# A change to a kernel

A Trainium2 kernel in Tile for eight cores. Each change is traced through the code before it is run; then its result is given, and at the end why.

## The inputs

From the reference program:

~~~python
kernel_name = 'mk_xattn_ffn_d2_seqx_r8_916309'
~~~

The reference program's inputs, by name, type and shape, before any split over the cores:

~~~text
x: bfloat16 [32, 64, 128]
ctx_1024: bfloat16 [32, 64, 128]
L0_xattn_Wq: bfloat16 [128, 128]
L0_xattn_bq: bfloat16 [128]
L0_xattn_Wk: bfloat16 [128, 128]
L0_xattn_bk: bfloat16 [128]
L0_xattn_Wv: bfloat16 [128, 128]
L0_xattn_bv: bfloat16 [128]
L0_xattn_Wo: bfloat16 [128, 128]
L0_xattn_bo: bfloat16 [128]
L0_ffn_w_gate: bfloat16 [128, 8]
L0_ffn_w_g: bfloat16 [8, 128, 176]
L0_ffn_w_u: bfloat16 [8, 128, 176]
L0_ffn_w_d: bfloat16 [8, 176, 128]
L1_xattn_Wq: bfloat16 [128, 128]
L1_xattn_bq: bfloat16 [128]
L1_xattn_Wk: bfloat16 [128, 128]
L1_xattn_bk: bfloat16 [128]
L1_xattn_Wv: bfloat16 [128, 128]
L1_xattn_bv: bfloat16 [128]
L1_xattn_Wo: bfloat16 [128, 128]
L1_xattn_bo: bfloat16 [128]
L1_ffn_gate_w: bfloat16 [128, 8]
L1_ffn_W1: bfloat16 [8, 128, 512]
L1_ffn_b1: bfloat16 [8, 512]
L1_ffn_W2: bfloat16 [8, 512, 128]
L1_ffn_b2: bfloat16 [8, 128]
~~~

## The kernel

This version passes the check below. Lines that stand in the diff are not repeated here, as marked.

~~~python
# ... lines 1 to 3 stand in the diff
ACT = mybir.ActivationFunctionType
ALU = mybir.AluOpType
AX = mybir.AxisListType
BF = mybir.dt.bfloat16
F16 = mybir.dt.float16
F32 = mybir.dt.float32
U32 = mybir.dt.uint32
EPS = 1e-5
def input_shard_spec():
    eight = ("core_a", "core_b", "hbm")
    return {"x": (eight, None, None), "ctx_1024": (eight, None, None)}
def _consts():
    p = np.arange(128)
    ident = np.eye(128, dtype=np.float16)
    mv = np.zeros((128, 2, 32), np.float16)
# ... lines 19 to 322 stand in the diff
~~~

## The check

Each version is built for the chip and then run in the instruction-level simulator with its race detector on. The run must end, and the outputs must be finite and agree with the reference within bounds. A version can fail by a data race, a semaphore race, a deadlock, NaN or inf, wrong values, a read of memory that it has not written, or a refusal by the build. The simulator fills memory that was never written with NaN and refuses most reads of bytes that still belong to an earlier tile. Tile gives a tile its slot at its first write; tiles of one tag take their slots in the order in which the code first writes them, while other ready work may be reordered; a deadlock over slots is found when the kernel is built.

## Change 1, to the kernel above

~~~diff
--- before.py
+++ after.py
@@ -1,3 +1,4 @@
+import contextlib
 import numpy as np
 import concourse.bass as bass
 from concourse import mybir
@@ -19,304 +20,314 @@
     for i in range(2):
         for c in range(32):
             mv[:, i, c] = (c // 8) == 2 * i + p // 64
-    c16 = np.concatenate([ident, mv.reshape(128, 64)], axis=1)
-    m4 = np.zeros((128, 4), np.float32)
+    m4 = np.zeros((128, 4), np.float16)
     for j in range(4):
-        m4[:, j] = ((p // 8) % 4 == j) / np.sqrt(8.0)
-    iota = np.tile(np.arange(8, dtype=np.float32), (128, 1))
-    c32 = np.concatenate([m4, iota, np.eye(128, dtype=np.float32)], axis=1)
-    return np.ascontiguousarray(c16), np.ascontiguousarray(c32)
+        m4[:, j] = (p // 8) % 4 == j
+    return np.ascontiguousarray(np.concatenate([ident, mv.reshape(128, 64), m4], axis=1))
 def kernel(tc, ins, outs):
     nc = tc.nc
-    c16_np, c32_np = _consts()
-    c16_d = nc.inline_tensor(c16_np, name="c16")
-    c32_d = nc.inline_tensor(c32_np, name="c32")
+    c16_d = nc.inline_tensor(_consts(), name="c16")
     out = outs[0]
     NC0, NC1 = 11, 32
-    import contextlib
+    RS8 = float(1.0 / np.sqrt(8.0))
     with contextlib.ExitStack() as es:
         cp = es.enter_context(tc.sbuf_pool(name="cp", bufs=1))
         wk = es.enter_context(tc.sbuf_pool(name="wk", bufs=2))
-        hp_ = es.enter_context(tc.sbuf_pool(name="hp", bufs=3))
+        hp_ = es.enter_context(tc.sbuf_pool(name="hp", bufs=4))
         pres = es.enter_context(tc.psum_pool(name="pres", bufs=1))
-        pmisc = es.enter_context(tc.psum_pool(name="pmisc", bufs=1))
+        big_ = es.enter_context(tc.psum_pool(name="pbig", bufs=6))
+        def big(shape, dt, name):
+            return big_.tile(shape, dt, name=name, tag="big")
+        nc.scalar.preload_act_table_set("natural_log_exp_and_others")
         x_sb = cp.tile([128, 2, 128], BF, name="x_sb")
         ctx_sb = cp.tile([128, 2, 128], BF, name="ctx_sb")
-        c16 = cp.tile([128, 192], F16, name="c16t")
-        c32 = cp.tile([128, 140], F32, name="c32t")
+        c16 = cp.tile([128, 196], F16, name="c16t")
         wn = [cp.tile([128, 4, 128], BF, name=f"wn{l}") for l in range(2)]
-        tokview = lambda a: a.rearrange("b s d -> (b s) d").rearrange("(t p) d -> p t d", p=128)
-        nc.sync.dma_start(out=x_sb[:], in_=tokview(ins["x"]))
-        nc.scalar.dma_start(out=c16[:], in_=c16_d[:, :])
-        nc.sync.dma_start(out=ctx_sb[:], in_=tokview(ins["ctx_1024"]))
-        for l in range(2):
-            for i, n in enumerate(("Wk", "Wq", "Wv", "Wo")):
-                nc.sync.dma_start(out=wn[l][:, i, :], in_=ins[f"L{l}_xattn_{n}"][:, :])
-            if l == 0:
-                nc.scalar.dma_start(out=c32[:], in_=c32_d[:, :])
-        vec = cp.tile([128, 6], BF, name="vec")
+        vec = [cp.tile([128, 3], BF, name=f"vec{l}") for l in range(2)]
         rows = [cp.tile([1, 128], BF, name=f"bo{l}") for l in range(2)]
-        with nc.allow_non_contiguous_dma(reason="bias columns"):
-            for l in range(2):
-                for i, n in enumerate(("bk", "bq", "bv")):
-                    nc.scalar.dma_start(out=vec[:, 3 * l + i:3 * l + i + 1],
-                                        in_=ins[f"L{l}_xattn_{n}"].rearrange("(p o) -> p o", o=1))
-                nc.scalar.dma_start(out=rows[l][:], in_=ins[f"L{l}_xattn_bo"].rearrange("(o d) -> o d", o=1))
         wgate = [cp.tile([128, 8], BF, name=f"wgate{l}") for l in range(2)]
-        nc.scalar.dma_start(out=wgate[0][:], in_=ins["L0_ffn_w_gate"][:, :])
-        nc.scalar.dma_start(out=wgate[1][:], in_=ins["L1_ffn_gate_w"][:, :])
         gbc = cp.tile([128, 8], BF, name="gbc")
-        nc.scalar.dma_start(out=gbc[:], in_=ins["L1_ffn_gate_w"][127:128, :].to_broadcast([128, 8]))
         wg = cp.tile([128, 8, 176], BF, name="wg")
         wu = cp.tile([128, 8, 176], BF, name="wu")
         wd = cp.tile([128, NC0, 128], BF, name="wd")
-        nc.sync.dma_start(out=wg[:], in_=ins["L0_ffn_w_g"].rearrange("e d m -> d e m"))
-        nc.sync.dma_start(out=wu[:], in_=ins["L0_ffn_w_u"].rearrange("e d m -> d e m"))
-        nc.sync.dma_start(out=wd[:], in_=ins["L0_ffn_w_d"].rearrange("e m d -> (e m) d").rearrange("(p c) d -> p c d", p=128))
         w1 = cp.tile([128, 8, 512], BF, name="w1")
         w1b = cp.tile([128, 8, 512], BF, name="w1b")
         w1e = cp.tile([128, 8, 512], BF, name="w1e")
         w2 = cp.tile([128, NC1, 128], BF, name="w2")
-        b2r = cp.tile([128, 128], BF, name="b2r")
+        b2s = cp.tile([128, 128], BF, name="b2s")
+        nc.gpsimd.memset(b2s[:], 0.0)
+        ones_row = cp.tile([1, 128], BF, name="ones_row")
+        nc.gpsimd.memset(ones_row[:], 1.0)
+        mhalf = cp.tile([128, 1], F32, name="mhalf")
+        nc.gpsimd.memset(mhalf[:], -0.5)
+        tokview = lambda a: a.rearrange("b s d -> (b s) d").rearrange("(t p) d -> p t d", p=128)
+        ld = nc.sync.dma_start
+        def ld_w(l, i, n):
+            ld(out=wn[l][:, i, :], in_=ins[f"L{l}_xattn_{n}"][:, :])
+        def ld_v(l, i, n):
+            with nc.allow_non_contiguous_dma(reason="bias column"):
+                ld(out=vec[l][:, i:i + 1], in_=ins[f"L{l}_xattn_{n}"].rearrange("(p o) -> p o", o=1))
+        ld(out=x_sb[:], in_=tokview(ins["x"]))
+        ld(out=c16[:], in_=c16_d[:, :])
+        ld(out=ctx_sb[:], in_=tokview(ins["ctx_1024"]))
+        ld_w(0, 0, "Wk")
+        ld_w(0, 1, "Wq")
+        ld_v(0, 0, "bk")
+        ld_v(0, 1, "bq")
+        ld_w(0, 2, "Wv")
+        ld_w(0, 3, "Wo")
+        ld(out=wgate[0][:], in_=ins["L0_ffn_w_gate"][:, :])
+        ld(out=wg[:], in_=ins["L0_ffn_w_g"].rearrange("e d m -> d e m"))
+        ld_v(0, 2, "bv")
+        ld(out=rows[0][:], in_=ins["L0_xattn_bo"].rearrange("(o d) -> o d", o=1))
+        ld(out=wu[:], in_=ins["L0_ffn_w_u"].rearrange("e d m -> d e m"))
+        ld(out=wd[:], in_=ins["L0_ffn_w_d"].rearrange("e m d -> (e m) d").rearrange("(p c) d -> p c d", p=128))
+        for i, n in enumerate(("Wk", "Wq", "Wv", "Wo")):
+            ld_w(1, i, n)
+        for i, n in enumerate(("bk", "bq", "bv")):
+            ld_v(1, i, n)
+        ld(out=rows[1][:], in_=ins["L1_xattn_bo"].rearrange("(o d) -> o d", o=1))
         W1 = ins["L1_ffn_W1"]
-        nc.sync.dma_start(out=w1[:], in_=W1.rearrange("e d f -> d e f"))
-        for e in range(8):
-            nc.sync.dma_start(out=w1b[:, e, :], in_=W1[e, 127:128, :].to_broadcast([128, 512]))
-        nc.sync.dma_start(out=w1e[127:128, :, :], in_=ins["L1_ffn_b1"].rearrange("(o e) f -> o e f", o=1))
-        nc.sync.dma_start(out=w2[:], in_=ins["L1_ffn_W2"].rearrange("e m d -> (e m) d").rearrange("(p c) d -> p c d", p=128))
-        for e in range(8):
-            nc.sync.dma_start(out=b2r[16 * e:16 * e + 16, :], in_=ins["L1_ffn_b2"][e:e + 1, :].to_broadcast([16, 128]))
+        for q in range(2):
+            ld(out=w1[:, 4 * q:4 * q + 4, :], in_=W1[4 * q:4 * q + 4].rearrange("e d f -> d e f"))
+            ld(out=w1b[:, 4 * q:4 * q + 4, :],
+               in_=W1[4 * q:4 * q + 4, 127:128, :].rearrange("e o f -> o e f").to_broadcast([128, 4, 512]))
+        ld(out=w1e[127:128, :, :], in_=ins["L1_ffn_b1"].rearrange("(o e) f -> o e f", o=1))
+        ld(out=wgate[1][:], in_=ins["L1_ffn_gate_w"][:, :])
+        ld(out=gbc[:], in_=ins["L1_ffn_gate_w"][127:128, :].to_broadcast([128, 8]))
+        ld(out=b2s[0:128:16, :], in_=ins["L1_ffn_b2"][:, :])
+        ld(out=w2[:], in_=ins["L1_ffn_W2"].rearrange("e m d -> (e m) d").rearrange("(p c) d -> p c d", p=128))
         ident = c16[:, 0:128]
         mv = c16[:, 128:192].rearrange("p (i c) -> p i c", i=2)
-        m4 = c32[:, 0:4]
-        iota = c32[:, 4:12]
-        id32 = c32[:, 12:140]
-        ones_row = cp.tile([1, 128], BF, name="ones_row")
-        nc.vector.memset(ones_row[:], 1.0)
-        b2s = cp.tile([128, 128], BF, name="b2s")
-        nc.gpsimd.tensor_scalar(out=b2s[:], in0=b2r[:], scalar1=1.0 / 16.0, scalar2=1.0, op0=ALU.mult, op1=ALU.mult)
-        for q in range(4):
-            nc.gpsimd.tensor_sub(out=w1e[0:127, 2 * q:2 * q + 2, :], in0=w1[0:127, 2 * q:2 * q + 2, :],
-                                 in1=w1b[0:127, 2 * q:2 * q + 2, :])
-        wgf = [cp.tile([128, 8], F32, name=f"wgf{l}") for l in range(2)]
-        nc.gpsimd.tensor_copy(out=wgf[0][:], in_=wgate[0][:])
-        nc.gpsimd.tensor_sub(out=wgf[1][:], in0=wgate[1][:], in1=gbc[:])
-        vecf = cp.tile([128, 6], F32, name="vecf")
-        nc.vector.tensor_copy(out=vecf[:], in_=vec[:])
-        xres = pres.tile([128, 2, 256], F32, name="xres")
+        m4 = cp.tile([128, 4], F32, name="m4")
+        nc.vector.tensor_copy(out=m4[:], in_=c16[:, 192:196])
+        id32 = cp.tile([128, 128], F32, name="id32")
+        nc.gpsimd.tensor_copy(out=id32[:], in_=ident)
+        v4 = [cp.tile([128, 16, 2, 32], F16, name=f"v4_{l}") for l in range(2)]
+        for l in range(2):
+            nc.gpsimd.memset(v4[l][:], 0.0)
+        k4 = [cp.tile([128, 4, 4, 64], F16, name=f"k4_{l}") for l in range(2)]
+        wT = [cp.tile([128, 4, 128], BF, name=f"wT{l}") for l in range(2)]
+        vecf = [cp.tile([128, 2], F32, name=f"vecf{l}") for l in range(2)]
+        bkm = [cp.tile([128, 4], F32, name=f"bkm{l}") for l in range(2)]
+        for l in range(2):
+            nc.gpsimd.tensor_copy(out=vecf[l][:], in_=vec[l][:, 0:2])
+            nc.gpsimd.tensor_scalar(out=bkm[l][:], in0=m4[:], scalar1=vecf[l][:, 0:1], scalar2=1.0,
+                                    op0=ALU.mult, op1=ALU.mult)
+        xres = [pres.tile([128, 512], F32, name=f"xres{t}") for t in range(2)]
         def res(t):
-            return xres[:, t, 0:128]
+            return xres[t][:, 0:128]
         def acc(t, lhsT, rhs, start=False):
             nc.tensor.matmul(res(t), lhsT=lhsT, rhs=rhs, start=start, stop=True, skip_group_check=True)
-        for t in range(2):
-            acc(t, ident, x_sb[:, t, :], start=(t == 0))
         def layernorm(src, xn, ncol):
-            st = wk.tile([128, 2, 6], F32, name="st")
-            ag = wk.tile([128, 2, 2], F32, name="ag")
-            rstd = wk.tile([128, 2], F32, name="rstd")
-            lnv = wk.tile([128, 2], F32, name="lnv")
-            for t in range(2):
-                nc.vector.bn_stats(out=st[:, t, :], in_=src(t))
-            for t in range(2):
-                nc.vector.bn_aggr(out=ag[:, t, :], in_=st[:, t, :])
-            ve = wk.tile([128, 2], F32, name="ve")
-            nc.vector.tensor_scalar_add(out=ve[:], in0=ag[:, :, 1], scalar1=EPS)
-            nc.scalar.activation(out=lnv[:], in_=ve[:], func=ACT.Ln)
-            nc.scalar.activation(out=rstd[:], in_=lnv[:], func=ACT.Exp, scale=-0.5)
-            for t in range(2):
-                nc.vector.tensor_scalar(out=xn[:, t, 0:ncol], in0=src(t)[:, 0:ncol], scalar1=ag[:, t, 0:1],
-                                        scalar2=rstd[:, t:t + 1], op0=ALU.subtract, op1=ALU.mult)
-        def kv_prep(l, pool, tag):
-            wT = cp.tile([128, 4, 128], BF, name=f"wT{l}")
-            pw = pool.tile([128, 4, 128], F32, name="pw", tag=tag)
-            for i in range(4):
-                nc.tensor.matmul(pw[:, i, :], lhsT=wn[l][:, i, :], rhs=ident, start=True, stop=True)
-            nc.vector.tensor_copy(out=wT[:], in_=pw[:])
-            pk = pool.tile([128, 256], F32, name="pk", tag=tag)
-            nc.tensor.matmul(pk[:], lhsT=wT[:, 0, :], rhs=ctxT[:], start=True, stop=True)
-            k4 = cp.tile([128, 4, 4, 64], F16, name=f"k4_{l}")
+            st = wk.tile([128, 6], F32, name="st")
+            ag = wk.tile([128, 2], F32, name="ag")
+            rstd = wk.tile([128, 1], F32, name="rstd")
+            nc.vector.bn_stats(out=st[:], in_=src)
+            nc.vector.bn_aggr(out=ag[:], in_=st[:])
+            ve = wk.tile([128, 1], F32, name="ve")
+            nc.vector.tensor_scalar_add(out=ve[:], in0=ag[:, 1:2], scalar1=EPS)
+            nc.gpsimd.tensor_tensor(out=rstd[:], in0=ve[:], in1=mhalf[:], op=ALU.pow)
+            nc.vector.tensor_scalar(out=xn[:, 0:ncol], in0=src[:, 0:ncol], scalar1=ag[:, 0:1], scalar2=rstd[:],
+                                    op0=ALU.subtract, op1=ALU.mult)
+        def w_prep(l, a, eng):
+            pw = big([128, 2, 128], F32, "pw")
+            for i in range(2):
+                nc.tensor.matmul(pw[:, i, :], lhsT=wn[l][:, 2 * a + i, :], rhs=ident, start=True, stop=True)
+            eng(out=wT[l][:, 2 * a:2 * a + 2, :], in_=pw[:])
+        def k_prep(l, engs):
+            pk = big([128, 256], F32, "pk")
+            nc.tensor.matmul(pk[:], lhsT=wT[l][:, 0, :], rhs=ctxT[:], start=True, stop=True)
+            pkv = pk[:].rearrange("p (b k) -> p b k", b=4)
             for j in range(4):
-                nc.vector.tensor_scalar(out=k4[:, :, j, :], in0=pk[:].rearrange("p (b k) -> p b k", b=4),
-                                        scalar1=vecf[:, 3 * l:3 * l + 1], scalar2=m4[:, j:j + 1],
-                                        op0=ALU.add, op1=ALU.mult)
-            pv = pool.tile([128, 4, 128], F32, name="pv", tag=tag)
+                if engs[j] == "A":
+                    nc.scalar.activation(out=k4[l][:, :, j, :], in_=pkv, func=ACT.Identity, scale=m4[:, j:j + 1],
+                                         bias=bkm[l][:, j:j + 1])
+                else:
+                    nc.vector.tensor_scalar(out=k4[l][:, :, j, :], in0=pkv, scalar1=m4[:, j:j + 1],
+                                            scalar2=bkm[l][:, j:j + 1], op0=ALU.mult, op1=ALU.add)
+        def v_prep(l, engs):
+            pv = big([128, 4, 128], F32, "pv")
             for b in range(4):
-                nc.tensor.matmul(pv[:, b, :], lhsT=ctxT2[:, b, :, :], rhs=wT[:, 2, :], start=True, stop=True)
-            v4 = cp.tile([128, 16, 2, 32], F16, name=f"v4_{l}")
-            nc.vector.tensor_tensor(out=v4[:], in0=pv[:].rearrange("p b (g c) -> p (b g) c", g=4).unsqueeze(2).to_broadcast([128, 16, 2, 32]),
-                                    in1=mv.unsqueeze(1).to_broadcast([128, 16, 2, 32]), op=ALU.mult)
-            return wT, k4, v4
-        def attention(l, src, wT, k4, v4, big):
-            xn = wk.tile([128, 2, 128], F16, name="xn")
+                nc.tensor.matmul(pv[:, b, :], lhsT=ctxT2[:, b, :, :], rhs=wT[l][:, 2, :], start=True, stop=True)
+            for i in range(2):
+                for u in range(2):
+                    c = 8 * (2 * i + u)
+                    eng = nc.scalar.copy if engs[2 * i + u] == "A" else nc.vector.tensor_copy
+                    eng(out=v4[l][64 * u:64 * u + 64, :, i, c:c + 8],
+                        in_=pv[64 * u:64 * u + 64].rearrange("p b (g c) -> p (b g) c", g=4)[:, :, c:c + 8])
+        def attention(l, t, src):
+            xn = wk.tile([128, 128], F16, name="xn")
             layernorm(src, xn, 128)
-            pt = big.tile([128, 2, 128], F16, name="pt", tag="big")
-            for t in range(2):
-                nc.tensor.transpose(pt[:, t, :], xn[:, t, :], ident)
-            xnT = wk.tile([128, 256], F16, name="xnT")
-            nc.vector.tensor_copy(out=xnT[:], in_=pt[:].rearrange("p t d -> p (t d)"))
-            pq = big.tile([128, 256], F32, name="pq", tag="big")
-            nc.tensor.matmul(pq[:], lhsT=wT[:, 1, :], rhs=xnT[:], start=True, stop=True)
-            qT = wk.tile([128, 256], F16, name="qT")
-            nc.vector.tensor_scalar_add(out=qT[:], in0=pq[:], scalar1=vecf[:, 3 * l + 1:3 * l + 2])
-            S = [big.tile([128, 2, 4, 64], F32, name="S", tag="big") for g in range(4)]
-            for g in range(4):
-                for b in range(4):
-                    P, b2 = b // 2, b % 2
-                    nc.tensor.matmul(S[g][64 * b2:64 * b2 + 64, P, :, :], lhsT=qT[32 * g:32 * g + 32, 64 * b:64 * b + 64],
-                                     rhs=k4[32 * g:32 * g + 32, b, :, :], start=True, stop=True)
-            nm = wk.tile([128, 4, 2, 4], F16, name="nm")
-            p = wk.tile([128, 8, 256], F16, name="p")
-            for g in range(4):
-                nc.vector.tensor_reduce(out=nm[:, g, :, :], in_=S[g][:], axis=AX.X, op=ALU.max, negate=True)
-                ST = big.tile([128, 2, 256], F32, name="ST", tag="big")
+            pt = big([128, 128], F16, "pt")
+            nc.tensor.transpose(pt[:], xn[:], ident)
+            xnT = wk.tile([128, 128], F16, name="xnTa")
+            nc.vector.tensor_copy(out=xnT[:], in_=pt[:])
+            pq = big([128, 128], F32, "pq")
+            nc.tensor.matmul(pq[:], lhsT=wT[l][:, 1, :], rhs=xnT[:], start=True, stop=True)
+            qT = wk.tile([128, 128], F16, name="qT")
+            nc.vector.tensor_scalar_add(out=qT[:], in0=pq[:], scalar1=vecf[l][:, 1:2])
+            nm = wk.tile([128, 2, 8], F16, name="nm")
+            p = wk.tile([128, 8, 128], F16, name="p")
+            for gp in range(2):
+                S = big([128, 2, 4, 64], F32, "S")
+                for g2 in range(2):
+                    g = 2 * gp + g2
+                    for b2 in range(2):
+                        nc.tensor.matmul(S[64 * b2:64 * b2 + 64, g2, :, :],
+                                         lhsT=qT[32 * g:32 * g + 32, 64 * b2:64 * b2 + 64],
+                                         rhs=k4[l][32 * g:32 * g + 32, 2 * t + b2, :, :], start=True, stop=True)
+                nc.vector.tensor_reduce(out=nm[:, gp, :], in_=S[:].rearrange("p g j k -> p (g j) k"), axis=AX.X,
+                                        op=ALU.max, negate=True)
+                ST = big([128, 2, 2, 128], F32, "ST")
                 first = True
-                for i in range(2):
-                    for b in range(4):
-                        nc.tensor.matmul(ST[:, i, 64 * b:64 * b + 64], lhsT=k4[32 * g:32 * g + 32, b, 2 * i:2 * i + 2, :],
-                                         rhs=qT[32 * g:32 * g + 32, 64 * b:64 * b + 64], start=first, stop=False,
-                                         skip_group_check=True)
-                        first = False
-                for i in range(2):
-                    for P in range(2):
+                for g2 in range(2):
+                    g = 2 * gp + g2
+                    for i in range(2):
+                        for b2 in range(2):
+                            nc.tensor.matmul(ST[:, g2, i, 64 * b2:64 * b2 + 64],
+                                             lhsT=k4[l][32 * g:32 * g + 32, 2 * t + b2, 2 * i:2 * i + 2, :],
+                                             rhs=qT[32 * g:32 * g + 32, 64 * b2:64 * b2 + 64], start=first, stop=False,
+                                             skip_group_check=True)
+                            first = False
+                for g2 in range(2):
+                    for i in range(2):
                         for u in range(2):
-                            nc.tensor.matmul(ST[64 * u:64 * u + 64, i, 128 * P:128 * P + 128],
-                                             lhsT=nm[:, g, P, 2 * i + u:2 * i + u + 1].to_broadcast([128, 64]),
+                            c = 4 * g2 + 2 * i + u
+                            nc.tensor.matmul(ST[64 * u:64 * u + 64, g2, i, :],
+                                             lhsT=nm[:, gp, c:c + 1].to_broadcast([128, 64]),
                                              rhs=ident, start=False, stop=True, skip_group_check=True)
-                nc.scalar.activation(out=p[:, 2 * g:2 * g + 2, :], in_=ST[:], func=ACT.Exp)
-            od = big.tile([128, 2, 256], F32, name="od", tag="big")
+                nc.scalar.activation(out=p[:, 4 * gp:4 * gp + 4, :], in_=ST[:].rearrange("p g i q -> p (g i) q"),
+                                     func=ACT.Exp, scale=RS8)
+            od = big([128, 2, 128], F32, "od")
             for g in range(4):
                 for i in range(2):
                     h = 2 * g + i
                     nc.tensor.matmul(od[32 * g:32 * g + 32, 1, :], lhsT=mv[:, i, :], rhs=p[:, h, :], start=(i == 0),
                                      stop=(i == 1), skip_group_check=True)
-                for b in range(4):
+                for b2 in range(2):
                     for i in range(2):
                         h = 2 * g + i
-                        nc.tensor.matmul(od[32 * g:32 * g + 32, 0, 64 * b:64 * b + 64], lhsT=v4[:, 4 * b + g, i, :],
-                                         rhs=p[:, h, 64 * b:64 * b + 64], start=False, stop=(i == 1), skip_group_check=True)
-            lnd = wk.tile([128, 256], F32, name="lnd")
-            rd = wk.tile([128, 256], F32, name="rd")
+                        nc.tensor.matmul(od[32 * g:32 * g + 32, 0, 64 * b2:64 * b2 + 64],
+                                         lhsT=v4[l][:, 4 * (2 * t + b2) + g, i, :],
+                                         rhs=p[:, h, 64 * b2:64 * b2 + 64], start=False, stop=(i == 1), skip_group_check=True)
+            lnd = wk.tile([128, 128], F32, name="lnd")
+            rd = wk.tile([128, 128], F32, name="rd")
             nc.scalar.activation(out=lnd[:], in_=od[:, 1, :], func=ACT.Ln)
             nc.scalar.activation(out=rd[:], in_=lnd[:], func=ACT.Exp, scale=-1.0)
-            oT = wk.tile([128, 256], F16, name="oT")
+            oT = wk.tile([128, 128], F16, name="oT")
             nc.vector.tensor_tensor(out=oT[:], in0=od[:, 0, :], in1=rd[:], op=ALU.mult)
-            for t in range(2):
-                acc(t, ones_row[:], rows[l][:])
-                acc(t, vec[:, 3 * l + 2:3 * l + 3].to_broadcast([128, 128]), wT[:, 3, :])
-            for t in range(2):
-                acc(t, oT[:, 128 * t:128 * t + 128], wT[:, 3, :])
-        def route(xnT32, wgt, pool, tag):
-            lg = pool.tile([128, 2, 8], F32, name="lg", tag=tag)
-            for t in range(2):
-                nc.tensor.matmul(lg[:, t, :], lhsT=xnT32[:, 128 * t:128 * t + 128], rhs=wgt[:], start=True, stop=True)
-            lgs = wk.tile([128, 2, 8], F32, name="lgs")
-            nc.vector.tensor_copy(out=lgs[:], in_=lg[:])
-            mx = wk.tile([128, 2, 8], F32, name="mx")
-            ix = wk.tile([128, 2, 8], U32, name="ix")
-            ixf = wk.tile([128, 2, 2], F32, name="ixf")
-            for t in range(2):
-                nc.vector.max(out=mx[:, t, :], in_=lgs[:, t, :])
-                nc.vector.max_index(out=ix[:, t, :], in_max=mx[:, t, :], in_values=lgs[:, t, :])
-            nc.vector.tensor_copy(out=ixf[:], in_=ix[:, :, 0:2])
-            d = wk.tile([128, 2], F32, name="d")
-            nc.vector.tensor_sub(out=d[:], in0=mx[:, :, 0], in1=mx[:, :, 1])
-            th = wk.tile([128, 2], F32, name="th")
-            nc.scalar.activation(out=th[:], in_=d[:], func=ACT.Tanh, scale=0.5)
-            gg = wk.tile([128, 2, 2], F32, name="gg")
-            nc.vector.tensor_scalar(out=gg[:, :, 0], in0=th[:], scalar1=0.5, scalar2=0.5, op0=ALU.mult, op1=ALU.add)
-            nc.vector.tensor_scalar(out=gg[:, :, 1], in0=th[:], scalar1=-0.5, scalar2=0.5, op0=ALU.mult, op1=ALU.add)
-            oh = wk.tile([128, 2, 2, 8], F32, name="oh")
-            for t in range(2):
-                for k in range(2):
-                    nc.vector.tensor_scalar(out=oh[:, t, k, :], in0=iota, scalar1=ixf[:, t, k:k + 1], scalar2=gg[:, t, k:k + 1],
-                                            op0=ALU.is_equal, op1=ALU.mult)
-            gr = wk.tile([128, 2, 8, 16], F16, name="gr")
-            nc.vector.tensor_tensor(out=gr[:], in0=oh[:, :, 0, :].unsqueeze(3).to_broadcast([128, 2, 8, 16]),
-                                    in1=oh[:, :, 1, :].unsqueeze(3).to_broadcast([128, 2, 8, 16]), op=ALU.add)
-            pg = pool.tile([128, 2, 128], F32, name="pg", tag=tag)
-            for t in range(2):
-                nc.tensor.matmul(pg[:, t, :], lhsT=gr[:, t, :, :], rhs=ident, start=True, stop=True)
-            G = wk.tile([128, 256], BF, name="G")
-            nc.vector.tensor_copy(out=G[:], in_=pg[:].rearrange("p t d -> p (t d)"))
+            acc(t, ones_row[:], rows[l][:])
+            acc(t, vec[l][:, 2:3].to_broadcast([128, 128]), wT[l][:, 3, :])
+            acc(t, oT[:], wT[l][:, 3, :])
+        def route(xnT_r, wgt):
+            lg = big([128, 8], F32, "lg")
+            nc.tensor.matmul(lg[:], lhsT=xnT_r, rhs=wgt, start=True, stop=True)
+            mx = wk.tile([128, 8], F32, name="mx")
+            nc.vector.max(out=mx[:], in_=lg[:])
+            nb = wk.tile([128, 1], F32, name="nb")
+            nc.vector.tensor_scalar(out=nb[:], in0=mx[:, 0:1], scalar1=mx[:, 1:2], scalar2=-0.5, op0=ALU.add, op1=ALU.mult)
+            th = wk.tile([128, 8], F32, name="th")
+            nc.scalar.activation(out=th[:], in_=lg[:], func=ACT.Tanh, bias=nb[:])
+            hm = wk.tile([128, 8], F32, name="hm")
+            nc.vector.tensor_scalar(out=hm[:], in0=lg[:], scalar1=mx[:, 1:2], scalar2=0.5, op0=ALU.is_ge, op1=ALU.mult)
+            gr = wk.tile([128, 8, 16], F16, name="gr")
+            nc.vector.scalar_tensor_tensor(out=gr[:], in0=th[:].unsqueeze(2).to_broadcast([128, 8, 16]), scalar=1.0,
+                                           in1=hm[:].unsqueeze(2).to_broadcast([128, 8, 16]), op0=ALU.add, op1=ALU.mult)
+            pg = big([128, 128], F32, "pg")
+            nc.tensor.matmul(pg[:], lhsT=gr[:], rhs=ident, start=True, stop=True)
+            G = wk.tile([128, 128], BF, name="G")
+            nc.vector.tensor_copy(out=G[:], in_=pg[:])
             return G
-        def ffn_in(ncol):
-            xn = wk.tile([128, 2, 128], F32, name="xn32")
-            if ncol < 128:
-                nc.vector.memset(xn[:, :, 127:128], 1.0)
-            layernorm(res, xn, ncol)
-            pt = pmisc.tile([128, 2, 128], F32, name="pt32", tag="misc")
-            for t in range(2):
-                nc.tensor.transpose(pt[:, t, :], xn[:, t, :], id32)
-            xnT = wk.tile([128, 256], F16, name="xnT")
-            nc.vector.tensor_copy(out=xnT[:], in_=pt[:].rearrange("p t d -> p (t d)"))
-            xnT32 = wk.tile([128, 256], F32, name="xnT32")
-            nc.scalar.copy(out=xnT32[:], in_=pt[:].rearrange("p t d -> p (t d)"))
-            return xnT, xnT32
         def bc(G, n):
-            return G[:].unsqueeze(1).to_broadcast([128, n, 256])
-        with tc.psum_pool(name="pa0", bufs=6) as big:
-            pc = big.tile([128, 2, 128], F32, name="pc", tag="big")
-            for t in range(2):
-                nc.tensor.matmul(pc[:, t, :], lhsT=ctx_sb[:, t, :], rhs=ident, start=True, stop=True)
-            ctxT = cp.tile([128, 256], BF, name="ctxT")
-            nc.vector.tensor_copy(out=ctxT[:], in_=pc[:].rearrange("p t d -> p (t d)"))
-            ctxT2 = cp.tile([128, 4, 2, 64], BF, name="ctxT2")
-            nc.gpsimd.tensor_copy(out=ctxT2[:], in_=ctxT[:].rearrange("p (b k) -> p b k", b=4).unsqueeze(2).to_broadcast([128, 4, 2, 64]))
-            kv0 = kv_prep(0, big, "big")
-            attention(0, lambda t: x_sb[:, t, :], *kv0, big)
-        kv1 = kv_prep(1, pmisc, "misc")
-        with tc.psum_pool(name="pf0", bufs=3) as big:
-            xnT, xnT32 = ffn_in(128)
+            return G[:].unsqueeze(1).to_broadcast([128, n, 128])
+        def ffn0(t):
+            xn = wk.tile([128, 128], F32, name="xn32")
+            layernorm(res(t), xn, 128)
+            pt = big([128, 128], F32, "pt32")
+            nc.tensor.transpose(pt[:], xn[:], id32[:])
+            xnT = wk.tile([128, 128], F16, name="xnT")
+            xnT32 = wk.tile([128, 128], F32, name="xnT32")
+            nc.vector.tensor_copy(out=xnT32[:], in_=pt[:])
+            nc.scalar.copy(out=xnT[:], in_=pt[:])
+            G = route(xnT32[:], wgf[0][:])
             wgv = wg[:].rearrange("p e m -> p (e m)").rearrange("p (q c) -> p c q", c=NC0)
             wuv = wu[:].rearrange("p e m -> p (e m)").rearrange("p (q c) -> p c q", c=NC0)
-            G = None
             for c0 in range(0, NC0, 4):
                 n = min(4, NC0 - c0)
-                pg_ = big.tile([128, 4, 256], F32, name="pg_", tag="big")
-                pu_ = big.tile([128, 4, 256], F32, name="pu_", tag="big")
+                pg_ = big([128, 4, 128], F32, "pg_")
+                pu_ = big([128, 4, 128], F32, "pu_")
                 for c in range(n):
                     nc.tensor.matmul(pg_[:, c, :], lhsT=wgv[:, c0 + c, :], rhs=xnT[:], start=True, stop=True)
                 for c in range(n):
                     nc.tensor.matmul(pu_[:, c, :], lhsT=wuv[:, c0 + c, :], rhs=xnT[:], start=True, stop=True)
-                if G is None:
-                    G = route(xnT32, wgf[0], pmisc, "misc")
-                s = hp_.tile([128, 4, 256], BF, name="s")
+                s = hp_.tile([128, 4, 128], BF, name="s")
                 nc.scalar.activation(out=s[:, 0:n, :], in_=pg_[:, 0:n, :], func=ACT.Silu)
-                sg = hp_.tile([128, 4, 256], BF, name="sg")
-                nc.gpsimd.tensor_mul(out=sg[:, 0:n, :], in0=s[:, 0:n, :], in1=bc(G, n))
-                h = hp_.tile([128, 4, 256], BF, name="h")
-                nc.vector.tensor_mul(out=h[:, 0:n, :], in0=sg[:, 0:n, :], in1=pu_[:, 0:n, :])
+                su = hp_.tile([128, 4, 128], BF, name="su")
+                nc.vector.tensor_mul(out=su[:, 0:n, :], in0=s[:, 0:n, :], in1=pu_[:, 0:n, :])
+                h = hp_.tile([128, 4, 128], BF, name="h")
+                nc.vector.tensor_mul(out=h[:, 0:n, :], in0=su[:, 0:n, :], in1=bc(G, n))
                 for c in range(n):
-                    for t in range(2):
-                        acc(t, h[:, c, 128 * t:128 * t + 128], wd[:, c0 + c, :])
-        with tc.psum_pool(name="pa1", bufs=6) as big:
-            attention(1, res, *kv1, big)
-        with tc.psum_pool(name="pf1", bufs=3) as big:
-            xnT, xnT32 = ffn_in(127)
+                    acc(t, h[:, c, :], wd[:, c0 + c, :])
+        def ffn1(t):
+            xn = wk.tile([128, 128], F16, name="xn1")
+            nc.gpsimd.memset(xn[:, 127:128], 1.0)
+            layernorm(res(t), xn, 127)
+            pt = big([128, 128], F16, "pt1")
+            nc.tensor.transpose(pt[:], xn[:], ident)
+            xnT = wk.tile([128, 128], F16, name="xnT1")
+            nc.vector.tensor_copy(out=xnT[:], in_=pt[:])
+            G = route(xnT[:], wgf[1][:])
             w1v = w1e[:].rearrange("p e m -> p (e m)").rearrange("p (q c) -> p c q", c=NC1)
-            G = None
+            acc(t, G[:], b2s[:])
             for c0 in range(0, NC1, 4):
-                pz = big.tile([128, 4, 256], F32, name="pz", tag="big")
+                pz = big([128, 4, 128], F32, "pz")
                 for c in range(4):
                     nc.tensor.matmul(pz[:, c, :], lhsT=w1v[:, c0 + c, :], rhs=xnT[:], start=True, stop=True)
-                if G is None:
-                    G = route(xnT32, wgf[1], pmisc, "misc")
-                    for t in range(2):
-                        acc(t, G[:, 128 * t:128 * t + 128], b2s[:])
-                a = hp_.tile([128, 4, 256], BF, name="a")
+                a = hp_.tile([128, 4, 128], BF, name="a")
                 nc.scalar.activation(out=a[:], in_=pz[:], func=ACT.Gelu)
-                h = hp_.tile([128, 4, 256], BF, name="h")
+                h = hp_.tile([128, 4, 128], BF, name="h1")
                 nc.vector.tensor_mul(out=h[:], in0=a[:], in1=bc(G, 4))
                 for c in range(4):
-                    for t in range(2):
-                        acc(t, h[:, c, 128 * t:128 * t + 128], w2[:, c0 + c, :])
-        y = cp.tile([128, 256], BF, name="y")
-        every = cp.tile([128, 8, 256], BF, name="every")
+                    acc(t, h[:, c, :], w2[:, c0 + c, :])
+        pc = big([128, 2, 128], F32, "pc")
         for t in range(2):
-            nc.vector.tensor_copy(out=y[:, 128 * t:128 * t + 128], in_=res(t))
-        with tc.collective(replica_groups=[list(range(8))], shared_outs=[every[:]], sems=1) as cc:
-            (recv,) = cc.sems
-            cc.remote_dma_broadcast_einops(every[:], y[:], remote_sem=recv, repeat="R p f -> S p R f")
-            cc.wait_inc(recv, 16, acquire=[every[:]])
-        nc.sync.dma_start(out=out.rearrange("b s d -> (b s) d").rearrange("(r t p) d -> p r t d", r=8, p=128),
-                          in_=every[:].rearrange("p r (t d) -> p r t d", t=2))
+            nc.tensor.matmul(pc[:, t, :], lhsT=ctx_sb[:, t, :], rhs=ident, start=True, stop=True)
+        ctxT = cp.tile([128, 256], BF, name="ctxT")
+        nc.scalar.copy(out=ctxT[:], in_=pc[:].rearrange("p t d -> p (t d)"))
+        ctxT2 = cp.tile([128, 4, 2, 64], BF, name="ctxT2")
+        nc.gpsimd.tensor_copy(out=ctxT2[:], in_=ctxT[:].rearrange("p (b k) -> p b k", b=4).unsqueeze(2).to_broadcast([128, 4, 2, 64]))
+        w_prep(0, 0, nc.vector.tensor_copy)
+        k_prep(0, "VAVA")
+        for t in range(2):
+            acc(t, ident, x_sb[:, t, :], start=True)
+        attention(0, 0, x_sb[:, 0, :])
+        w_prep(0, 1, nc.scalar.copy)
+        v_prep(0, "AAAA")
+        attention(0, 1, x_sb[:, 1, :])
+        wgf = [cp.tile([128, 8], F32, name="wgf0"), cp.tile([128, 8], F16, name="wgf1")]
+        nc.gpsimd.tensor_copy(out=wgf[0][:], in_=wgate[0][:])
+        nc.gpsimd.tensor_sub(out=wgf[1][:], in0=wgate[1][:], in1=gbc[:])
+        for q in range(8):
+            nc.gpsimd.tensor_sub(out=w1e[0:127, q:q + 1, :], in0=w1[0:127, q:q + 1, :], in1=w1b[0:127, q:q + 1, :])
+        ffn0(0)
+        ffn0(1)
+        w_prep(1, 0, nc.scalar.copy)
+        w_prep(1, 1, nc.scalar.copy)
+        k_prep(1, "AAAA")
+        v_prep(1, "AAAA")
+        attention(1, 0, res(0))
+        attention(1, 1, res(1))
+        ffn1(0)
+        ffn1(1)
+        ov = out.rearrange("b s d -> (b s) d").rearrange("(r t p) d -> t p r d", r=8, p=128)
+        ys = [cp.tile([128, 128], BF, name=f"y{t}") for t in range(2)]
+        evs = [cp.tile([128, 8, 128], BF, name=f"every{t}") for t in range(2)]
+        for t in range(2):
+            nc.vector.tensor_copy(out=ys[t][:], in_=res(t))
+        for t in range(2):
+            with tc.collective(replica_groups=[list(range(8))], shared_outs=[evs[t][:]], sems=1) as cc:
+                (recv,) = cc.sems
+                cc.remote_dma_broadcast_einops(evs[t][:], ys[t][:], remote_sem=recv, repeat="R p f -> S p R f")
+                cc.wait_inc(recv, 16, acquire=[evs[t][:]])
+            nc.sync.dma_start(out=ov[t], in_=evs[t][:])
~~~

### Trace

1. Hunks in diff order.
- Imports and `_consts`: `contextlib` moves to the top. One f16 constant [128,196] replaces two; `m4` is a 0/1 mask without 1/sqrt(8), and `iota` is gone.
- Pools: `hp` 4 buffers, `pres` 1, one PSUM pool `pbig` of 6 under tag "big". `xres` becomes two tiles.
- Loads: all on `nc.sync`. `b2s` gets a memset plus rows 0:128:16; `w1b` comes in two broadcasts.
- Setup: `m4`, `id32`, `v4`, `k4`, `wT`, `vecf`, `bkm` are created up front.
- Helpers: `layernorm` per token tile with `ALU.pow`; `kv_prep` split into `w_prep`, `k_prep`, `v_prep`; `attention`, `route` and the FFNs work per `t`.
- Driver: a new call order, then two collectives and two output DMAs.

2. PSUM count. `xres0` and `xres1` are [128,512] F32, 2048 bytes, one bank each. Each "big" tile is at most 2048 bytes (`pv`, `S`, `ST`, `pg_`, `pz`: 512 F32). 2 + 6 = 8 banks, exactly the chip's eight. Two residuals in two banks also make `acc(t, ident, x_sb[:, t, :], start=True)` harmless: each start clears only its own bank.

3. Does the score scale survive? `k4` is now k·m + bk·m, because `bkm` is `m4` times the bk column. The maximum is taken unscaled, `nm` is added through `ident`, and `scale=RS8` multiplies the difference inside Exp. The 1/sqrt(8) has moved from `m4` to the Exp, with the same result.

4. `S` and `ST` now hold two values of g in one bank. For gp=0, g2=0 uses rows 0:32 of `qT` and `k4`, g2=1 rows 32:64, and both write one tile, where before each g had its own. The Trainium skill's PSUM page says different row tiles cannot access one bank at the same time and that software must order them. Consecutive matmuls: g=0,b2=0 writes partitions 0–63, g=0,b2=1 writes 64–127, then g=1,b2=0 writes 0–63 from another row group. Queue order alone does not separate these on the chip. This stays open as a possible bank conflict; whether the simulator models two TensorE writes this way is not shown.

5. `ST` bits otherwise: one `start=True` at g2=0,i=0,b2=0 with 128 output columns clears all four quadrants. The later seven matmuls find clear bits and overwrite, and the `nm` matmuls add. `od`: for each g the denominator with i=0 clears that quadrant, i=1 adds; the numerator columns 0:128 find clear bits at i=0 and add at i=1. Consistent.

6. `v_prep` values. For i=0,u=1, c=8: partitions 64:128, columns 8:16 of each 32-wide group. The old mask was `(c // 8) == 2 * i + p // 64`, i.e. 1 for those partitions. For i=1,u=1, c=24 likewise. The rest is the memset zero, so a completed `v4` equals the old one.

7. `route`: nb = -(m1+m2)/2. For the top expert tanh(d/2), for the second tanh(-d/2); `hm` is 0.5 where the logit is at least m2. (1+tanh)·0.5 gives the two softmax gates, replicated 16 times. `b2s` carries b2[e] only on row 16e and zero on the other 15, so `acc(t, G[:], b2s[:])` adds each bias once.

8. Who writes `wT[0]` before its reads? `wT` is allocated as [128,4,128] with no memset. `w_prep(l, a, eng)` writes only `wT[l][:, 2 * a:2 * a + 2, :]`. The driver reads:
   - `w_prep(0, 0, nc.vector.tensor_copy)`: writes slices 0 and 1 (Wk, Wq).
   - `k_prep(0, "VAVA")`: reads slice 0, written.
   - `attention(0, 0, x_sb[:, 0, :])`: `pq` reads slice 1, written. Its tail then runs `acc(t, vec[l][:, 2:3].to_broadcast([128, 128]), wT[l][:, 3, :])` and `acc(t, oT[:], wT[l][:, 3, :])`, reading slice 3.
   - `w_prep(0, 1, nc.scalar.copy)`: first writes slices 2 and 3, after that call.

   Could scheduling repair the order? Tile derives dependencies from the order in which the code issues accesses. The later write of slice 3 becomes a write-after-read behind the matmuls of `attention(0, 0)`, so it is ordered to land after them. No earlier line touches slice 3; `cp` has bufs=1 and this tile has its own name, so nothing else filled it. The slot itself exists, since `w_prep(0, 0)` wrote first.

9. The same call also reads `v4[0]` in the numerator: `lhsT=v4[l][:, 4 * (2 * t + b2) + g, i, :]`. There the memset is earlier, so the bytes are finite zeros: `v_prep(0, "AAAA")` comes too late. Taken alone that would give attention output 0 for tile t=0, wrong values; but it is met together with the unwritten slice 3.

10. Does layer 1 share this? `w_prep(1, 0)`, `w_prep(1, 1)`, `k_prep(1)`, `v_prep(1)` all precede `attention(1, 0)`. No. `attention(0, 1)` follows its preparation too. `wgf` is assigned before `ffn0(0)` calls it.

11. Tail: `ys[t]` and `evs[t]` are separate per t; each collective waits 16 on its own `recv` with `acquire` before the DMA to `ov[t]`, and the two views cover disjoint token rows. `ALU.pow` on GpSimd has SBUF operands only; the Trainium skill does not say whether the operation is accepted there.

12. Weighing. The read of `wT[0][:, 3, :]` inside `attention(0, 0)` precedes any write of those bytes on every schedule. The simulator fills them with NaN, so the matmul would carry NaN into `xres0` unless the read is reported itself; the cause is the unwritten read. The row-tile sharing of step 4 is only possible, and the zero `v4[0]` is hidden behind the same call. The forecast is a failure by reading never-written memory, with NaN as the nearest alternative label.

Verdict before the run: it reads memory that it has not written, or goes out of bounds (chance of passing: 3 in 100).

### Result

The version read memory that it had not written, or went out of bounds.

~~~text
concourse.bass_interp.WorkerFailure: Worker process crashed during simulation: 1 (exit code 1), 2 (exit code 1), 4 (exit code 1), 5 (exit code 1), 6 (exit code 1), 8 (exit code 1)
Worker 1 raised RuntimeError: Attempt to read data for sbuf tensor wT0_177 (id: 34) accessed memory that's uninitialized
(The other workers' errors are in this exception's `raised`, and on stderr.)
~~~

## Trying a fix

Steps 8 and 9 found this fault. The message's `wT0_177` is `wT[0]`, whose slices 2 and 3 are first written by `w_prep(0, 1, nc.scalar.copy)`, after `attention(0, 0, ...)` has read slice 3. `v_prep(0, "AAAA")` is late as well, so both calls belong before it.

~~~diff
--- before.py
+++ after.py
@@ -302,7 +302,7 @@
         for t in range(2):
             acc(t, ident, x_sb[:, t, :], start=True)
-        attention(0, 0, x_sb[:, 0, :])
         w_prep(0, 1, nc.scalar.copy)
         v_prep(0, "AAAA")
+        attention(0, 0, x_sb[:, 0, :])
         attention(0, 1, x_sb[:, 1, :])
         wgf = [cp.tile([128, 8], F32, name="wgf0"), cp.tile([128, 8], F16, name="wgf1")]
~~~

With both calls moved up, slices 2 and 3 of `wT[0]` and the values of `v4[0]` are written before `attention(0, 0, ...)` reads them, in the order that layer 1 already uses. The calls and the count of tiles stay the same; only the sequence of `big` tiles changes, each with its uses close by. What remains are faults that the early stop hid: the shared banks of step 4, `ALU.pow`, and the two collectives at the end. Chance of passing: 77 in 100.

The patched version failed with a data race.

~~~text
concourse.bass_interp.WorkerRaceCondition: Worker process crashed during simulation: 1 (exit code 1), 2 (exit code 1), 3 (exit code 1), 4 (exit code 1), 5 (exit code 1), 6 (exit code 1), 7 (exit code 1), 8 (exit code 1)
Worker 1 raised bass_rust.PsumBankConflict: PSUM bank conflict (core 0): PE WRITE(S_241) and the earlier PE WRITE(S_241) both use PSUM bank 7, partitions 0-31, and nothing orders them: the earlier instruction is PE instruction #40 and engine PE is only synchronized with PE instructions through #38. PSUM collision: two Tensor Engine matmuls from different row tiles (stationary operands at SBUF partitions 0 and 32, tiling mode 32x64) write the same PSUM bank quadrant (partitions 0-63 and 0-63) without ordering. The PE array runs different row tiles of one tiling mode concurrently; on trn2 this i [cut]
[cut]
~~~

### A second try, on top of the first

The first fault is gone, and one that it hid now shows: the one left open in step 4. `PE WRITE(S_241)` in bank 7 is a write of `S`. Its stationary operand is `qT[32 * g:32 * g + 32, ...]`, so g=0 and g=1 give the start partitions 0 and 32. The change put both into one [128, 2, 4, 64] tile, 2048 bytes, one bank. The columns differ, but queue order does not order two row tiles of one tiling mode, and the earlier write, #40, lies past #38. The message is cut after that. `ST` has the same slip with `k4` as the stationary operand, and gp=1 repeats both at 64 and 96. Each row tile needs a bank of its own: one `S` and one `ST` per g, as before the change. Reordering the matmuls would still leave both row tiles in one bank.

~~~diff
--- before.py
+++ after.py
@@ -168,36 +168,29 @@
             qT = wk.tile([128, 128], F16, name="qT")
             nc.vector.tensor_scalar_add(out=qT[:], in0=pq[:], scalar1=vecf[l][:, 1:2])
-            nm = wk.tile([128, 2, 8], F16, name="nm")
+            nm = wk.tile([128, 4, 4], F16, name="nm")
             p = wk.tile([128, 8, 128], F16, name="p")
-            for gp in range(2):
-                S = big([128, 2, 4, 64], F32, "S")
-                for g2 in range(2):
-                    g = 2 * gp + g2
+            for g in range(4):
+                S = big([128, 4, 64], F32, "S")
+                for b2 in range(2):
+                    nc.tensor.matmul(S[64 * b2:64 * b2 + 64, :, :],
+                                     lhsT=qT[32 * g:32 * g + 32, 64 * b2:64 * b2 + 64],
+                                     rhs=k4[l][32 * g:32 * g + 32, 2 * t + b2, :, :], start=True, stop=True)
+                nc.vector.tensor_reduce(out=nm[:, g, :], in_=S[:], axis=AX.X, op=ALU.max, negate=True)
+                ST = big([128, 2, 128], F32, "ST")
+                first = True
+                for i in range(2):
                     for b2 in range(2):
-                        nc.tensor.matmul(S[64 * b2:64 * b2 + 64, g2, :, :],
-                                         lhsT=qT[32 * g:32 * g + 32, 64 * b2:64 * b2 + 64],
-                                         rhs=k4[l][32 * g:32 * g + 32, 2 * t + b2, :, :], start=True, stop=True)
-                nc.vector.tensor_reduce(out=nm[:, gp, :], in_=S[:].rearrange("p g j k -> p (g j) k"), axis=AX.X,
-                                        op=ALU.max, negate=True)
-                ST = big([128, 2, 2, 128], F32, "ST")
-                first = True
-                for g2 in range(2):
-                    g = 2 * gp + g2
-                    for i in range(2):
-                        for b2 in range(2):
-                            nc.tensor.matmul(ST[:, g2, i, 64 * b2:64 * b2 + 64],
-                                             lhsT=k4[l][32 * g:32 * g + 32, 2 * t + b2, 2 * i:2 * i + 2, :],
-                                             rhs=qT[32 * g:32 * g + 32, 64 * b2:64 * b2 + 64], start=first, stop=False,
-                                             skip_group_check=True)
-                            first = False
-                for g2 in range(2):
-                    for i in range(2):
-                        for u in range(2):
-                            c = 4 * g2 + 2 * i + u
-                            nc.tensor.matmul(ST[64 * u:64 * u + 64, g2, i, :],
-                                             lhsT=nm[:, gp, c:c + 1].to_broadcast([128, 64]),
-                                             rhs=ident, start=False, stop=True, skip_group_check=True)
-                nc.scalar.activation(out=p[:, 4 * gp:4 * gp + 4, :], in_=ST[:].rearrange("p g i q -> p (g i) q"),
-                                     func=ACT.Exp, scale=RS8)
+                        nc.tensor.matmul(ST[:, i, 64 * b2:64 * b2 + 64],
+                                         lhsT=k4[l][32 * g:32 * g + 32, 2 * t + b2, 2 * i:2 * i + 2, :],
+                                         rhs=qT[32 * g:32 * g + 32, 64 * b2:64 * b2 + 64], start=first, stop=False,
+                                         skip_group_check=True)
+                        first = False
+                for i in range(2):
+                    for u in range(2):
+                        c = 2 * i + u
+                        nc.tensor.matmul(ST[64 * u:64 * u + 64, i, :],
+                                         lhsT=nm[:, g, c:c + 1].to_broadcast([128, 64]),
+                                         rhs=ident, start=False, stop=True, skip_group_check=True)
+                nc.scalar.activation(out=p[:, 2 * g:2 * g + 2, :], in_=ST[:], func=ACT.Exp, scale=RS8)
             od = big([128, 2, 128], F32, "od")
             for g in range(4):
~~~

Each `S` and each `ST` now holds one row tile, as in the version before the change. Eight `big` tiles replace four in each attention call, over the same 6 slots; each is released after its one reader, so no deadlock over slots is expected. `p[:, 2 * g:2 * g + 2, :]` keeps the layout that `od` reads. What remains is unseen code further on: the FFNs, the accuracy of the result and the two collectives. Chance of passing: 80 in 100.

The patched version passed the check.

The run confirms both repairs: `wT[0]` is filled before its read, and the bank conflict is gone; no chip ran it. It cures both faults. Given up are preparation after `attention(0, 0, ...)` and pairing two g per reduction and Exp. The `S` and `ST` splits were not run apart. "Each `S` and each `ST` now holds one row tile" is false for `ST`: its `nm` matmuls take all 128 partitions as `lhsT`. "Each row tile needs a bank of its own" is stricter than the rule: two row tiles may use one bank when something orders their writes, as the reader and the release of a tile do when its slot is used again.

## Why change 1 failed

First fault: bytes that a matmul takes as weights must be written before they are read in program order. The rule comes from the check and from Tile's taking dependencies from the code's order. In the kernel before the change, `kv_prep` copied all four slices before `attention` ran. A chip would be harmed too (not run): it would multiply stale bytes as Wo and use a zero `v4` for the first token tile.

Second fault, hidden by the first: two row tiles of one tiling mode may not write one bank and quadrant without an order, even in disjoint columns, because the array can run them at once. The rule comes from the Trainium skill's PSUM page and from the second run's message. Before the change each g had its own `S` and `ST` tile, each filling its own bank, so neighbouring values of g never met in one. On a chip such writes can raise a collision error or leave wrong sums.

The trace in hindsight. Step 8 decided the first failure. Step 4 had the second: its doubt whether the simulator models two TensorE writes is settled by the run after the first try, which reports the `S` writes. Step 12 was too mild in calling that sharing "only possible". Step 5 is false at "with 128 output columns": the first `ST` matmul writes `ST[:, 0, 0, 0:64]`, 128 partitions by 64 columns; its conclusion stands, since 128 partitions span four quadrants. Step 9's zero `v4[0]` was a real fault too, and is absent from the patched version by the same move. Step 11's doubt over `ALU.pow` on GpSimd closes for build and simulator, because the patched version keeps that line; for the chip it is not run. Step 11 is also wrong in the letter at "each collective waits 16": `cc.wait_inc` here only declares that the count will come, and the output DMA, which reads the acquired `evs[t]`, waits for it; the conclusion stands.

To carry over. When a preparation helper is split into parts that each fill some slices of one tile, check each slice index a consumer reads against the parts called before it, including reads at the consumer's tail. When PSUM tiles are merged, check that matmuls from different row tiles of one tiling mode do not come to write one bank and quadrant with nothing but queue order between them.
